# A change to a kernel

A Trainium2 kernel in raw Bass. Each change is traced through the code before it is run; then its result is given, and at the end why.

## The inputs

The reference program's inputs, by name, type and shape:

~~~text
L0_attn_x: float32 [4, 1024, 128]
L0_attn_w_in: float32 [128, 128]
L0_attn_log_lambda: float32 [128]
L0_attn_w_out: float32 [128, 128]
L0_attn_D_skip: float32 [128]
L0_attn_ln1_g: float32 [128]
L0_attn_ln1_b: float32 [128]
L0_attn_ln2_g: float32 [128]
L0_attn_ln2_b: float32 [128]
L0_attn_w1: float32 [256, 128]
L0_attn_b1: float32 [256]
L0_attn_w2: float32 [128, 256]
L0_attn_b2: float32 [128]
L0_ffn_router_w: float32 [128, 64]
L0_ffn_shared_gate_w: float32 [128, 64]
L0_ffn_shared_up_w: float32 [128, 64]
L0_ffn_shared_down_w: float32 [64, 128]
L0_ffn_expert_gate_k: float32 [64, 128, 64]
L0_ffn_expert_up_k: float32 [64, 128, 64]
L0_ffn_expert_down_k: float32 [64, 64, 128]
L1_ffn_router_w: float32 [32, 128]
L1_ffn_router_bias: float32 [32]
L1_ffn_gate_w: float32 [32, 128, 128]
L1_ffn_up_w: float32 [32, 128, 128]
L1_ffn_down_w: float32 [32, 128, 128]
L1_ffn_sgate_w: float32 [512, 128]
L1_ffn_sup_w: float32 [512, 128]
L1_ffn_sdown_w: float32 [128, 512]
~~~

## The kernel

This version passes the check below. Parts that the changes do not touch are left out, as marked.

~~~python
import concourse.bass as bass
from concourse import mybir
from contextlib import ExitStack
P = 128
SEQS, T, D = 4, 1024, 128
CH = 512
NT = CH // P
HALVES = T // CH
CHUNKS = SEQS * HALVES
TILES = SEQS * T // P
E0, I0 = 64, 64
E1 = 32
M0 = E0 * I0 // P
M1 = E1
U0 = M0 + 1
U1 = M1 + 4
HEADS, HD = 16, 8
HG = HEADS // 4
# ... lines 19 to 24 stand in the diff
V_END = 9
S_IN, S_OUT, S_W1, S_W2, S_R0, S_R1 = 0, 128, 256, 512, 768, 832
# ... lines 27 to 38 left out
def order1(half):
    entries, s, total = [], 0, len(STEPS[half]) + TAIL
    for t in range(U1):
        if t < HG:
            entries.append(("stack", t))
        entries.append(("unit", t))
        while s < total and s * (U1 - 3) < (t - 1) * total:
# ... lines 46 to 52 left out
ORDER0 = [("unit", t) for t in range(U0)]
class Beside:
    def __init__(self, parts=iter(())):
        self.parts = parts
        self.due = next(parts, None)
    def after(self, unit):
        while self.due is not None and self.due <= unit:
            self.due = next(self.parts, None)
def two_layers(nc, x, weights0, weights1, small, vectors, bias1, constants, x1, out):
    F, R, I = mybir.dt.float32, mybir.dt.float32r, mybir.dt.int32
    ALU, ACT, AX = mybir.AluOpType, mybir.ActivationFunctionType, mybir.AxisListType
    ctx = ExitStack()
    with ctx:
        def sb(name, shape, dt=F):
# ... lines 67 to 69 left out
        x_ln = sb("x_ln", [P, NT, D])
        x_res = sb("x_res", [P, NT, D])
        w_hi = sb("w_hi", [P, U1, 3, P], R)
        w_lo = sb("w_lo", [P, U1, 3, P], R)
        stage = sb("stage", [P, RING, 3 * P])
# ... lines 75 to 79 left out
        router_hi = sb("router_hi", [P, E0 + E1], R)
        router_lo = sb("router_lo", [P, E0 + E1], R)
        onehot1 = sb("onehot1", [2 * E1, E1], R)
        sel = sb("sel", [P, 4, P], R)
        sel0_keys = sb("sel0_keys", [P, E0 * I0], R)
        sel0 = sel0_keys
# ... lines 86 to 92 left out
        x2 = x2_flat.rearrange("p (t d) -> p t d", t=NT)
        prob = work[:, :].rearrange("p (a j t) -> p a j t", a=2, j=4)
        values = sb("values", [P, HALVES * NT, HEADS, VW])
        xn = sb("xn", [P, NT, D])
        rows = sb("rows", [P, NT, D])
# ... lines 98 to 103 left out
        cst = sb("cst", [P, C_SEL])
# ... lines 105 to 113 left out
        aff = sb("aff", [P, NT, E0])
        scores1 = sb("scores1", [P, NT, E1 + 4])
        picked = sb("picked", [P, NT, E0])
# ... lines 117 to 119 left out
        ident = cst[:, C_ID:C_ID + P]
        ps = ctx.enter_context(nc.psum_tensor("ps", [P, 8, 512], F))
# ... lines 122 to 124 left out
        whi_done = [sem("whi_done0"), sem("whi_done1")]
        wlo_done = [sem("wlo_done0"), sem("wlo_done1")]
        setup_act, setup_dve = sem("setup_act"), sem("setup_dve")
        v_step = sem("v_step")
        waited_dve, waited_pool, waited_sp = map(sem, ("waited_dve", "waited_pool", "waited_sp"))
        names = ("norm_done xn_done pe_xt xhi_done xlo_done pe_logits pe_mask mask_rows mask_done "
                 "y_done pe_gt x_new").split()
        L = [{n: sem(f"{n}{i}") for n in names} for i in range(2)]
        unit = "pe_g pe_u pe_m gate_act gate_done prod_done hid_done hhi_done hlo_done pe_down".split()
        N = [{n: sem(f"{n}{i}") for n in unit} for i in range(2)]
        u0_done, pe_ut, u_done, pe_up, v_done, y_scan = map(sem, "u0_done pe_ut u_done pe_up v_done y_scan".split())
        pe_z, z_done, pe_zt, h0_done, pe_ht, h_done = map(sem, "pe_z z_done pe_zt h0_done pe_ht h_done".split())
        pe_f, relu_done, pe_z2, z2_done, pe_z2t, s_done = map(sem, "pe_f relu_done pe_z2 z2_done pe_z2t s_done".split())
        aff_exp = sem("aff_exp")
        logit_done, score_exp, val_done, y_tanh = map(sem, "logit_done score_exp val_done y_tanh".split())
# ... lines 140 to 142 left out
        def nth(b, half, per_chunk, k):
            return b * (HALVES * per_chunk) + (half * per_chunk + k)
# ... lines 145 to 148 left out
        def causal_after(half, s):
            before = 2 * sum(diagonal(0, k) for _, k in STEPS[0]) * half
            return before + 2 * sum(diagonal(half, k) for _, k in STEPS[half][:s + 1])
# ... lines 152 to 154 left out
        UNITS, MASKED, ORDER = (U0, U1), (M0, M1), ((ORDER0, ORDER0), ORDER1)
        def slot(layer, half, t):
            return (half * UNITS[layer] + t) % 2
        STAGE_USES = [(U0 + RING - 1 - r) // RING for r in range(RING)]
        def staged(layer, t):
            r = (t + layer * U0) % RING
            return r, 16 * (t // RING + 1) if not layer else 16 * ((t + U0) // RING + 1)
        block = ctx.enter_context(nc.Block())
        @block.sync
        def _(sp):
            def tiles(dram, b, half):
                return dram.rearrange("(t p) d -> p t d", p=P)[:, bass.ds(b * (2 * NT) + half * NT, NT), :]
            def load_ln(src, b, half):
                sp.dma_start(x_ln[:, :, :], tiles(src, b, half)).then_inc(s_xln, 16)
            def load_units(layer, src):
                for t in range(UNITS[layer]):
                    if t >= RING:
                        sp.wait_ge(wlo_done[layer], t - RING + 1)
                    elif layer:
                        sp.wait_ge(wlo_done[0], U0 - RING + t + 1)
                    r, _ = staged(layer, t)
                    sp.dma_start(stage[:, r, :], src[t, :, :]).then_inc(s_stage[r], 16)
# ... lines 177 to 179 left out
            def load_res(src, b, half):
                sp.dma_start(x_res[:, :, :], tiles(src, b, half)).then_inc(s_xres, 16)
            def next_ln(layer, b, half, src, next_b, next_half):
                wait_alone(L[layer]["xn_done"], nth(b, half, 1, 1))
                load_ln(src, next_b, next_half)
            def store(layer, b, half, dst):
                wait_alone(L[layer]["x_new"], nth(b, half, 1, 1))
                sp.dma_start(tiles(dst, b, half), x_res[:, :, :]).then_inc(s_store[layer], 16)
                wait_alone(s_store[layer], 16 * nth(b, half, 1, 1))
            def rows(layer, src, dst, last_loads, units):
                load_res(src, 0, 0)
                next_ln(layer, 0, 0, src, 0, 1)
                with sp.Fori(0, SEQS - 1) as b:
                    next_ln(layer, b, 1, src, b + 1, 0)
                    store(layer, b, 0, dst)
                    load_res(src, b, 1)
                    next_ln(layer, b + 1, 0, src, b + 1, 1)
                    store(layer, b, 1, dst)
                    load_res(src, b + 1, 0)
                last_loads()
                store(layer, SEQS - 1, 0, dst)
                load_res(src, SEQS - 1, 1)
                units()
                store(layer, SEQS - 1, 1, dst)
            sp.dma_start(cst[:, :], constants[:, 0:C_SEL]).then_inc(s_small, 16)
            load_ln(x, 0, 0)
            sp.dma_start(vec[:, :], vectors).then_inc(s_small, 16)
            sp.dma_start(sel_raw[:, :], constants[:, C_SEL:C_END]).then_inc(s_small, 16)
            sp.dma_start(small_sb[:, :], small).then_inc(s_small, 16)
            sp.dma_start(bias_sb[:, :], bias1.partition_broadcast(P)).then_inc(s_small, 16)
            load_units(0, weights0)
            rows(0, x, x1, lambda: next_ln(0, SEQS - 1, 1, x1, 0, 0), lambda: load_units(1, weights1))
            rows(1, x1, out, lambda: None, lambda: None)
        @block.scalar
        def _(act):
            act.wait_ge(s_small, 80)
            nc.scalar.activation(lam[:, 0:1], vec[:, V_LL:V_LL + 1], ACT.Exp, scale=-1.0).then_inc(setup_act, 1)
            nc.scalar.activation(sel[:, :, :].rearrange("p a b -> p (a b)"), sel_raw[:, :], ACT.Copy).then_inc(setup_act, 1)
            nc.scalar.activation(onehot1[:, :], cst[0:2 * E1, C_OH1:C_OH1 + E1], ACT.Copy).then_inc(setup_act, 1)
            def split_hi(layer, t):
                r, count = staged(layer, t)
                act.wait_ge(s_stage[r], count)
                if layer and t < U0:
# ... lines 223 to 228 stand in the diff
                                                scale=rstd[:, 1, t:t + 1])
                last.then_inc(done, 1)
            def prelude0(b, half):
                c = L[0]
                def at(k, per=1):
                    return nth(b, half, per, k)
# ... lines 235 to 273 stand in the diff
                c = L[1]
                def at(k, per=1):
                    return nth(b, half, per, k)
                yield 6
                act.wait_ge(c["norm_done"], at(1))
                normalise(x_ln, xn, c["xn_done"])
                yield 8
                act.wait_ge(c["pe_xt"], at(1))
                nc.scalar.activation(x_hi[:, half, :], ps[:, A_BANK, :], ACT.Copy).then_inc(c["xhi_done"], 1)
                yield 15
                act.wait_ge(logit_done, at(1))
                nc.scalar.activation(aff[:, :, 0:E1], aff[:, :, 0:E1], ACT.Exp).then_inc(score_exp, 1)
# ... lines 286 to 292 stand in the diff
                    act.wait_ge(n["hid_done"], nth(b, half, units, t + 1))
                    if not first or t >= 2:
# ... lines 295 to 302 left out
                for kind, t in ORDER[layer][half]:
                    if kind == "unit":
                        a = slot(layer, half, t)
                        act.wait_ge(n["pe_g"], nth(b, half, units, t + 1))
                        if not first or t >= 2:
                            act.wait_ge(n["hid_done"], nth(b, half, units, t - 1))
                        nc.scalar.activation(gate[:, a, :], ps[:, 2 * pair_of(layer, half, kind, t), :],
                                             ACT.Tanh if layer else ACT.Silu,
                                             scale=0.5 if layer else 1.0).then_inc(n["gate_act"], 1)
                        if not first or t >= 1:
                            hi(t - 1)
# ... lines 314 to 321 stand in the diff
                                             ACT.Copy).then_inc(q_done, 1)
                    elif t < len(STEPS[half]):
                        step, c0 = STEP0[half] + t, first_col(half, STEPS[half][t][1])
                        for p in range(2):
                            act.wait_ge(pe_s, b * (2 * ALL_STEPS) + 2 * step + p + 1)
                            if (not first or t >= 2) and p == 0:
                                act.wait_ge(pe_pv, b * ALL_STEPS + step - 1)
                            bank = 2 * pair_of(layer, half, kind, t, p)
                            nc.scalar.activation(prob[:, step % 2, 2 * p:2 * p + 2, c0:CH], ps[:, bank:bank + 2, c0:CH],
                                                 ACT.Exp, scale=HD ** -0.5).then_inc(exp_done, 1)
                if final:
# ... lines 333 to 349 stand in the diff
            chunk(1, SEQS - 1, 1, Beside(), final=True)
        @block.vector
        def _(dve):
# ... lines 353 to 360 left out
            def norm(src, done, first, second, third):
                yield first
                for t in range(NT):
                    last = nc.vector.bn_stats(stats[:, t, :], src[:, t, :])
                link_alone(last)
                for t in range(NT):
                    last = nc.vector.bn_aggr(mv[:, t, :], stats[:, t, :])
                link(last)
                link(nc.vector.tensor_scalar(var[:, :], mv[:, :, 1], LN_EPS, None, ALU.add))
                yield second
                link(nc.vector.tensor_scalar(rstd[:, 0, :].bitcast(I), var[:, :].bitcast(I), -0.5, 1597463007.0,
                                             ALU.mult, ALU.add))
                for i in range(3):
                    y, y2 = rstd[:, i % 2, :], rstd[:, (i + 1) % 2, :]
                    link(nc.vector.tensor_tensor(newton[:, :], y, y, ALU.mult))
                    if i == 1:
                        yield third
                    link(nc.vector.scalar_tensor_tensor(out=newton[:, :], in0=newton[:, :], scalar=-0.5, in1=var[:, :],
                                                        op0=ALU.mult, op1=ALU.mult))
                    link(nc.vector.scalar_tensor_tensor(out=y2, in0=newton[:, :], scalar=1.5, in1=y,
                                                        op0=ALU.add, op1=ALU.mult))
                nc.vector.scalar_tensor_tensor(out=shift[:, :], in0=mv[:, :, 0], scalar=-1.0, in1=rstd[:, 1, :],
                                               op0=ALU.mult, op1=ALU.mult).then_inc(done, 1)
            def spread(a, n):
                return a.unsqueeze(2).to_broadcast([P, NT, n])
            def bank_rows(bank):
                return ps[:, bank, :].rearrange("p (t d) -> p t d", t=NT)
            def mask_rows(neg, experts, c):
# ... lines 389 to 391 left out
                nc.vector.tensor_tensor(msk[:, :, experts:2 * experts], neg, msk[:, :, 0:experts],
                                        ALU.subtract).then_inc(c["mask_rows"], 1)
            def prelude0(b, half):
                c = L[0]
# ... lines 396 to 453 stand in the diff
                c = L[1]
                def at(k, per=1):
# ... lines 456 to 462 stand in the diff
                                        ALU.subtract).then_inc(c["xlo_done"], 1)
                yield 14
                dve.wait_ge(c["pe_logits"], at(1))
                lg = aff[:, :, 0:E1]
                link(nc.vector.tensor_tensor(lg, ps[:, A_BANK, 0:NT * E1].rearrange("p (t e) -> p t e", t=NT),
                                             bias_sb[:, :].unsqueeze(1).to_broadcast([P, NT, E1]), ALU.add))
                link(nc.vector.tensor_reduce(rsum[:, 0, :], lg, AX.X, ALU.max))
                nc.vector.tensor_tensor(lg, lg, spread(rsum[:, 0, :], E1), ALU.subtract).then_inc(logit_done, 1)
                yield 15
                dve.wait_ge(score_exp, at(1))
                link(nc.vector.tensor_reduce(rsum[:, 0, :], lg, AX.X, ALU.add))
                link(nc.vector.reciprocal(rsum[:, 1, :], rsum[:, 0, :]))
                link_alone(nc.vector.tensor_tensor(scores1[:, :, 0:E1], lg, spread(rsum[:, 1, :], E1), ALU.mult))
                yield 16
                for t in range(NT):
                    last = nc.vector.max(top8[:, t, :], scores1[:, t, 0:E1])
                link(last)
                link_alone(nc.vector.memset(top8[:, :, 4:8], -1.0))
                yield 17
                for t in range(NT):
                    last = nc.vector.match_replace(aff[:, t, 0:E1 + 4], top8[:, t, :], scores1[:, t, :], -2.0)
                link(last)
                yield 18
                pk = picked[:, :, 0:E1]
                link(nc.vector.scalar_tensor_tensor(out=pk, in0=aff[:, :, 0:E1], scalar=0.0, in1=scores1[:, :, 0:E1],
                                                    op0=ALU.max, op1=ALU.subtract))
                link(nc.vector.tensor_reduce(rsum[:, 0, :], pk, AX.X, ALU.add))
# ... lines 490 to 502 stand in the diff
                    nc.vector.scalar_tensor_tensor(out=g_t[:, :], in0=g_t[:, :], scalar=1.0, in1=ps[:, Y_BANK, :],
                                                   op0=ALU.add, op1=ALU.mult).then_inc(c["y_done"], 1)
                def residual(k):
                    dve.wait_ge(c["pe_gt"], nth(b, half, 1, k))
                    dve.wait_ge(s_xres, 16 * nth(b, half, 1, k + layer * CHUNKS))
                    link(nc.vector.scalar_tensor_tensor(
                        out=rows[:, :, :].rearrange("p t d -> p (t d)"),
                        in0=s_rows[:, half if k else 1 - half, :, :].rearrange("p t d -> p (t d)"), scalar=0.5 if layer else 1.0,
                        in1=ps[:, A_BANK, :], op0=ALU.mult, op1=ALU.mult))
                    nc.vector.tensor_tensor(x_res[:, :, :], x_res[:, :, :], rows[:, :, :], ALU.add).then_inc(c["x_new"], 1)
                def hidden(t):
                    a = slot(layer, half, t)
                    bank = 2 * pair_of(layer, half, "unit", t)
# ... lines 516 to 526 left out
                    if not first or t >= 2:
                        dve.wait_ge(n["hlo_done"], nth(b, half, units, t - 1))
                    other = ps[:, M_BANK if t < masked else bank + 1, :]
                    if layer:
                        ins = nc.vector.scalar_tensor_tensor(out=hd, in0=g, scalar=0.5, in1=other, op0=ALU.mult, op1=ALU.mult)
# ... lines 532 to 551 stand in the diff
                                              ps[:, 2 * pair_of(layer, half, kind, t) + 1, :]).then_inc(k_done, 1)
                    else:
# ... lines 554 to 556 left out
                        if last_of_group(half, t - 3):
# ... lines 558 to 560 left out
                            link(nc.vector.reciprocal(rden[:, :, :], o[:, :, :, HD]))
                            nc.vector.tensor_tensor(
                                s_rows[:, half, :, g * 32:(g + 1) * 32].rearrange("p t (j c) -> p t j c", j=4),
                                o[:, :, :, 0:HD], rden[:, :, :].unsqueeze(3).to_broadcast([P, NT, 4, HD]),
                                ALU.mult).then_inc(so_done, 1)
                if final:
# ... lines 567 to 569 left out
                beside.after(units)
            dve.wait_ge(s_small, 80)
            nc.vector.memset(scores1[:, :, E1:E1 + 4], -1.0)
            nc.vector.memset(values[:, :, :, HD:VW], 1.0)
# ... lines 574 to 586 stand in the diff
                    state.update(n=before, b=b * per_sequence)
                    chunk(layer, b, 1, Beside(pre(b + 1, 0)))
                    chunk(layer, b + 1, 0, Beside(pre(b + 1, 1)))
                if state["n"] - before != per_sequence:
                    raise ValueError(f"layer {layer}: {state['n'] - before} steps a sequence")
# ... lines 592 to 601 stand in the diff
        def _(pool):
            def chunk(layer, b, half, first=False, final=False):
                n, units = N[layer], UNITS[layer]
                def lo(t):
                    a = slot(layer, half, t)
                    pool.wait_ge(n["hhi_done"], nth(b, half, units, t + 1))
                    if not first or t >= 2:
                        pool.wait_ge(n["pe_down"], nth(b, half, units, t - 1))
# ... lines 610 to 617 stand in the diff
                            pool.wait_ge(exp_done, b * (2 * ALL_STEPS) + 2 * step + p + 1)
                            pool.sem_inc(waited_pool, 1)
                            part = prob[:, step % 2, 2 * p:2 * p + 2, c0:c0 + P]
                            nc.gpsimd.affine_select(out=part, in_=part, compare_op=ALU.is_ge, fill=0.0, base=0,
                                                    pattern=[[0, 2], [1, P]], channel_multiplier=-1)\
# ... lines 623 to 633 stand in the diff
                    chunk(layer, b, 1)
                    chunk(layer, b + 1, 0)
                chunk(layer, SEQS - 1, 1, final=True)
        @block.tensor
        def _(pe):
            mm = nc.tensor.matmul
            def transposes(bank, src, done):
                for t in range(NT):
                    last = nc.tensor.transpose(ps[:, bank, t * P:(t + 1) * P], src(t), ident)
# ... lines 643 to 660 left out
                a_read[:] = [reader]
            def prelude0(b, half):
# ... lines 663 to 709 stand in the diff
                c = L[1]
                def at(k, per=1):
                    return nth(b, half, per, k)
                yield 7
                pe.wait_ge(c["xn_done"], at(1))
                use_a((c["xlo_done"], at(1)))
                transposes(A_BANK, lambda t: xn[:, t, :], c["pe_xt"])
                yield 14
                use_a((logit_done, at(1)))
                logits(E1, E0, half).then_inc(c["pe_logits"], 1)
                yield 21
                pe.wait_ge(c["mask_rows"], at(1))
                use_a((c["mask_done"], at(1)))
                transposes(A_BANK, lambda t: msk[:, t, :], c["pe_mask"])
            def pair_readers(layer, b, half):
                n = N[layer]
                for kind, t in ORDER[layer][half]:
                    if kind == "unit":
                        yield ((n["prod_done"], nth(b, half, MASKED[layer], t + 1)) if t < MASKED[layer] else
                               (n["hid_done"], nth(b, half, UNITS[layer], t + 1)),)
                    elif kind == "stack":
# ... lines 731 to 734 left out
            def chunk(layer, b, half, beside, first=False, final=False):
                n, c, units, masked = N[layer], L[layer], UNITS[layer], MASKED[layer]
                before = [()] * 2 if first else list(pair_readers(layer, *((b, 0) if half else (b - 1, 1))))[-2:]
                readers = iter(before + list(pair_readers(layer, b, half)))
                def pair(kind, t, p=0):
                    for waited in next(readers):
                        pe.wait_ge(*waited)
                    return 2 * pair_of(layer, half, kind, t, p)
                def down(t):
                    a, w = slot(layer, half, t), t % units
                    pe.wait_ge(n["hlo_done"], nth(b, half, units, t + 1))
                    split3(ps[:, Y_BANK, :], w_hi[:, w, 2, :], w_lo[:, w, 2, :], h_hi[:, a, :], h_lo[:, a, :],
# ... lines 747 to 751 left out
                    pe.wait_ge(c["y_done"], nth(b, half, 1, k))
                    transposes(A_BANK, lambda t: g_t[:, t * P:(t + 1) * P], c["pe_gt"])
# ... lines 754 to 759 stand in the diff
                    if k == 0 and g > 0:
                        pe.wait_ge(o_done, nth(b, half, HG, g))
                    for j in range(4):
                        last = mm(ps[32 * j:32 * j + VW, O_BANK, c0:CH], values[:, k, 4 * g + j, :],
                                  prob[:, step % 2, j, c0:CH], start=k == 0, stop=k == NT * (half + 1) - 1)
                    last.then_inc(pe_pv, 1)
                def rest_of_unit(t):
                    if t == 2 and not first:
                        pe.wait_ge(c["y_done"], nth(b, half, 1, 0))
                    if t >= 2 or not first:
                        down(t - 2)
                    if t < masked:
                        if t == 0:
                            pe.wait_ge(c["mask_done"], nth(b, half, 1, 1))
                        if not first or t >= 1:
                            pe.wait_ge(n["hid_done"], nth(b, half, units, t))
                        if layer == 0:
                            last = mm(ps[:, M_BANK, :], sel0[:, t * P:(t + 1) * P], mask_t[:, half, :], start=True, stop=True)
                        else:
                            last = mm(ps[:, M_BANK, :], onehot1[:, t:t + 1].to_broadcast([2 * E1, P]),
                                      mask_t[0:2 * E1, half, :], start=True, stop=True)
                        last.then_inc(n["pe_m"], 1)
                    if t == 2 and not first:
                        gate_rows(0)
                    beside.after(t)
                xh, xl = x_hi[:, half, :], x_lo[:, half, :]
                rest = None
                for kind, t in ORDER[layer][half]:
                    if rest is not None and (kind != "step" or t >= len(STEPS[half])):
                        rest_of_unit(rest)
                        rest = None
                    if kind == "unit":
                        if first:
                            pe.wait_ge(wlo_done[layer], t + 1)
                        bank = pair(kind, t)
                        split3(ps[:, bank, :], w_hi[:, t, 0, :], w_lo[:, t, 0, :], xh, xl, True, True).then_inc(n["pe_g"], 1)
# ... lines 796 to 803 stand in the diff
                            mm(ps[:, bank + which, :], sel[r, 2 * which, :], xh[r, :], start=True, stop=False)
                            last = mm(ps[:, bank + which, :], sel[r, 2 * which + 1, :], xl[r, :], start=False, stop=True)
                        last.then_inc(pe_stack, 1)
                    else:
                        if t < len(STEPS[half]):
# ... lines 809 to 813 left out
                            for p in range(2):
                                if p == 1:
                                    if rest is not None:
# ... lines 817 to 820 left out
                                bank = pair(kind, t, p)
# ... lines 822 to 833 left out
                if rest is not None:
                    rest_of_unit(rest)
                if final:
                    down(units - 2)
                    down(units - 1)
# ... lines 839 to 846 stand in the diff
                chunk(0, b + 1, 0, Beside(prelude0(b + 1, 1)))
            a_read[:] = [(L[0]["x_new"], CHUNKS - 1)]
            chunk(0, SEQS - 1, 1, Beside(prelude1(0, 0)), final=True)
            pe.wait_ge(setup_act, 3)
            a_read.clear()
            chunk(1, 0, 0, Beside(prelude1(0, 1)), first=True)
            with pe.Fori(0, SEQS - 1) as b:
                chunk(1, b, 1, Beside(prelude1(b + 1, 0)))
                chunk(1, b + 1, 0, Beside(prelude1(b + 1, 1)))
            chunk(1, SEQS - 1, 1, Beside(), final=True)
def _pairs():
    table = {}
    for layer, orders in enumerate(((ORDER0, ORDER0), ORDER1)):
        i = 0
        for half, order in enumerate(orders):
            for kind, t in order:
                uses = 0 if kind == "step" and t >= len(STEPS[half]) else 2 if kind == "step" else 1
                for p in range(uses):
                    table[layer, half, kind, t, p] = i % 2
# ... lines 866 to 869 left out
def pair_of(layer, half, kind, t, p=0):
    return PAIRS[layer, half, kind, t, p]
# ... lines 872 to 879 left out
def _constants():
# ... lines 881 to 884 left out
    c[k, C_OH0 + k % E0] = 1.0
# ... lines 886 to 891 left out
def kernel(**inputs):
    import numpy as np
    import concourse.bacc as bacc
    from concourse.bass_utils import run_bass_kernel_spmd
    a = {k: np.asarray(v) for k, v in inputs.items()}
    def pairs(w):
        return w.reshape(M0, 2, P, I0).transpose(0, 2, 1, 3).reshape(M0, P, P)
# ... lines 899 to 901 left out
    ], U0)
    S = U1 - M1
# ... lines 904 to 907 left out
    ], U1)
# ... lines 909 to 915 left out
    arrays = {
        "x_dram": a["L0_attn_x"].reshape(SEQS * T, D), "weights0_dram": w0, "weights1_dram": w1,
# ... lines 918 to 922 left out
    args = [nc.dram_tensor(k, v.shape, mybir.dt.from_np(v.dtype), kind="ExternalInput").ap() for k, v in arrays.items()]
    out = nc.dram_tensor("out_dram", (SEQS * T, D), mybir.dt.float32, kind="ExternalOutput").ap()
    x1 = nc.dram_tensor("x1_dram", (SEQS * T, D), mybir.dt.float32, kind="Internal").ap()
    two_layers(nc, *args, x1, out)
    r = run_bass_kernel_spmd(nc, [arrays], core_ids=[0])
    return r.results[0]["out_dram"].reshape(SEQS, T, D)
~~~

## The check

Each version is built for the chip and then run in the instruction-level simulator with its race detector on. The run must end, and the outputs must be finite and agree with the reference within bounds. A version can fail by a data race, a semaphore race, a deadlock, NaN or inf, wrong values, a read of memory that it has not written, or a refusal by the build. The simulator fills memory that was never written with NaN and refuses most reads of bytes that still belong to an earlier tile.

## Change 1, to the kernel above

~~~diff
--- before.py
+++ after.py
@@ -19,6 +19,7 @@
 VW = HD + 1
 LN_EPS = 1e-5
 RING = 4
+AHEAD = 12
 C_ID, C_OH0, C_OH1, C_SEL = 0, 128, 192, 224
 C_END = 224 + 4 * P
 V_LL, V_D, V_G1, V_B1, V_G2, V_B2, V_FB, V_B = 0, 1, 2, 3, 4, 5, 6, 8
@@ -223,6 +224,8 @@
                     act.wait_ge(N[0]["pe_down"], nth(SEQS - 1, 1, U0, t + 1))
                 nc.scalar.activation(w_hi[:, t, :, :].rearrange("p a b -> p (a b)"), stage[:, r, :],
                                      ACT.Copy).then_inc(whi_done[layer], 1)
+            def splits(layer, ahead):
+                return lambda t: split_hi(layer, t + ahead) if 0 <= t + ahead < UNITS[layer] else None
             def normalise(src, dst, done):
                 for t in range(NT):
                     last = nc.scalar.activation(dst[:, t, :], src[:, t, :], ACT.Identity, bias=shift[:, t:t + 1],
@@ -235,39 +238,39 @@
                 yield 3
                 act.wait_ge(c["norm_done"], at(1, 3))
                 normalise(x_ln, xn, c["xn_done"])
-                yield 6
+                yield 7
                 act.wait_ge(c["pe_xt"], at(1))
                 nc.scalar.activation(x_hi[:, half, :], ps[:, A_BANK, :], ACT.Copy).then_inc(c["xhi_done"], 1)
-                yield 8
+                yield 9
                 act.wait_ge(c["norm_done"], at(2, 3))
                 normalise(xn, rows, u0_done)
-                yield 9
+                yield 10
                 act.wait_ge(c["pe_logits"], at(1))
                 nc.scalar.activation(aff[:, :, :].rearrange("p t e -> p (t e)"), ps[:, A_BANK, 0:NT * E0], ACT.Exp,
                                      scale=-1.0).then_inc(aff_exp, 1)
-                yield 10
+                yield 11
                 act.wait_ge(pe_ut, at(1))
                 nc.scalar.activation(u_t, ps[:, B_BANK, :], ACT.Identity, bias=vec[:, V_B1:V_B1 + 1],
                                      scale=vec[:, V_G1:V_G1 + 1]).then_inc(u_done, 1)
-                yield 12
+                yield 13
                 act.wait_ge(pe_up, at(1))
                 nc.scalar.activation(v_t, ps[:, A_BANK, :], ACT.Copy, scale=lam[:, 2:3]).then_inc(v_done, 1)
-                yield 20
+                yield 21
                 act.wait_ge(c["norm_done"], at(3, 3))
                 normalise(x2, rows, h0_done)
-                yield 22
+                yield 23
                 act.wait_ge(pe_ht, at(1))
                 nc.scalar.activation(v_t, ps[:, B_BANK, :], ACT.Identity, bias=vec[:, V_B2:V_B2 + 1],
                                      scale=vec[:, V_G2:V_G2 + 1]).then_inc(h_done, 1)
-                yield 23
+                yield 25
                 act.wait_ge(c["pe_mask"], at(1))
                 nc.scalar.activation(mask_t[:, half, :], ps[:, A_BANK, :], ACT.Copy).then_inc(c["mask_done"], 1)
-                yield 25
+                yield 27
                 for i, bank in enumerate((A_BANK, B_BANK)):
                     act.wait_ge(pe_f, at(i + 1, 2))
                     nc.scalar.activation(relu[:, i, :], ps[:, bank, :], ACT.Relu,
                                          bias=vec[:, V_FB + i:V_FB + i + 1]).then_inc(relu_done, 1)
-                yield 27
+                yield 29
                 act.wait_ge(pe_z2, at(1))
                 nc.scalar.activation(z_t, ps[:, A_BANK, :], ACT.Identity, bias=vec[:, V_B:V_B + 1]).then_inc(z2_done, 1)
             def prelude1(b, half):
@@ -286,7 +289,7 @@
                 yield 22
                 act.wait_ge(c["pe_mask"], at(1))
                 nc.scalar.activation(mask_t[0:2 * E1, half, :], ps[0:2 * E1, A_BANK, :], ACT.Copy).then_inc(c["mask_done"], 1)
-            def chunk(layer, b, half, beside, first=False, final=False, next_weights=False):
+            def chunk(layer, b, half, beside, first=False, final=False, split=None):
                 n, c, units = N[layer], L[layer], UNITS[layer]
                 def hi(t):
                     a = slot(layer, half, t)
@@ -314,8 +317,8 @@
                         if not first and t == 1:
                             experts_out(0)
                         beside.after(t)
-                        if next_weights and t >= 3:
-                            split_hi(1, t - 3)
+                        if split is not None:
+                            split(t)
                     elif kind == "stack":
                         act.wait_ge(pe_stack, nth(b, half, HG, t + 1))
                         nc.scalar.activation(q_stack[:, t, :], ps[:, 2 * pair_of(layer, half, kind, t), :],
@@ -333,17 +336,17 @@
                     hi(units - 1)
                     experts_out(1)
                 beside.after(units)
-            for t in range(U0):
+            first_prelude = Beside(prelude0(0, 0))
+            for t in range(AHEAD):
                 split_hi(0, t)
-            Beside(prelude0(0, 0)).after(U0)
-            chunk(0, 0, 0, Beside(prelude0(0, 1)), first=True)
+                first_prelude.after(3 * t)
+            first_prelude.after(U0)
+            chunk(0, 0, 0, Beside(prelude0(0, 1)), first=True, split=splits(0, AHEAD))
             with act.Fori(0, SEQS - 1) as b:
                 chunk(0, b, 1, Beside(prelude0(b + 1, 0)))
                 chunk(0, b + 1, 0, Beside(prelude0(b + 1, 1)))
-            chunk(0, SEQS - 1, 1, Beside(prelude1(0, 0)), final=True, next_weights=True)
-            for t in range(U0 - 3, U1):
-                split_hi(1, t)
-            chunk(1, 0, 0, Beside(prelude1(0, 1)), first=True)
+            chunk(0, SEQS - 1, 1, Beside(prelude1(0, 0)), final=True, split=splits(1, -3))
+            chunk(1, 0, 0, Beside(prelude1(0, 1)), first=True, split=splits(1, U0 - 3))
             with act.Fori(0, SEQS - 1) as b:
                 chunk(1, b, 1, Beside(prelude1(b + 1, 0)))
                 chunk(1, b + 1, 0, Beside(prelude1(b + 1, 1)))
@@ -396,58 +399,58 @@
                 def at(k, per=1):
                     return nth(b, half, per, k)
                 def ln2():
-                    yield 4
+                    yield 5
                     dve.wait_ge(c["xn_done"], at(1))
-                    yield from norm(xn, c["norm_done"], 4, 5, 7)
+                    yield from norm(xn, c["norm_done"], 5, 6, 8)
                 yield 0
                 dve.wait_ge(s_xln, 16 * at(1))
                 yield from norm(x_ln, c["norm_done"], 0, 1, 2)
                 second = Beside(ln2())
-                yield 4
-                second.after(4)
                 yield 5
                 second.after(5)
                 yield 6
+                second.after(6)
+                yield 7
                 dve.wait_ge(c["xhi_done"], at(1))
                 nc.vector.tensor_tensor(x_lo[:, half, :], ps[:, A_BANK, :], x_hi[:, half, :].bitcast(F),
                                         ALU.subtract).then_inc(c["xlo_done"], 1)
-                yield 7
-                second.after(7)
-                yield 9
+                yield 8
+                second.after(8)
+                yield 10
                 dve.wait_ge(aff_exp, at(1))
                 link(nc.vector.tensor_scalar(picked[:, :, :], aff[:, :, :], 1.0, None, ALU.add))
-                yield 10
+                yield 11
                 link_alone(nc.vector.reciprocal(aff[:, :, :], picked[:, :, :]))
-                yield 11
+                yield 12
                 for t in range(NT):
                     last = nc.vector.max(top8[:, t, :], aff[:, t, :])
                 link_alone(last)
-                yield 12
+                yield 13
                 dve.wait_ge(v_done, at(1))
                 if half:
                     link(nc.vector.tensor_copy(carry[:, :], y_t[:, CH - 1:CH]))
                 nc.vector.tensor_tensor_scan(y_t, lam[:, 0:1].to_broadcast([P, CH]), v_t,
                                              carry[:, 0:1] if half else 0.0, ALU.mult, ALU.add).then_inc(y_scan, 1)
-                yield 13
+                yield 14
                 for t in range(NT):
                     last = nc.vector.match_replace(picked[:, t, :], top8[:, t, :], aff[:, t, :], -1.0)
                 link(last)
-                yield 14
+                yield 15
                 dve.wait_ge(pe_z, at(1))
                 nc.vector.scalar_tensor_tensor(out=z_t, in0=u_t, scalar=vec[:, V_D:V_D + 1], in1=ps[:, B_BANK, :],
                                                op0=ALU.mult, op1=ALU.add).then_inc(z_done, 1)
-                yield 15
+                yield 16
                 link(nc.vector.scalar_tensor_tensor(out=picked[:, :, :], in0=picked[:, :, :], scalar=0.0,
                                                     in1=aff[:, :, :], op0=ALU.max, op1=ALU.subtract))
                 link(nc.vector.tensor_reduce(rsum[:, 0, :], picked[:, :, :], AX.X, ALU.add))
                 link(nc.vector.tensor_scalar(rsum[:, 1, :], rsum[:, 0, :], -1e-9, None, ALU.add))
-                yield 16
+                yield 17
                 dve.wait_ge(pe_zt, at(1))
                 link(nc.vector.tensor_tensor(x2, xn[:, :, :], bank_rows(A_BANK), ALU.add))
-                yield from norm(x2, c["norm_done"], 17, 18, 19)
-                yield 20
+                yield from norm(x2, c["norm_done"], 18, 19, 20)
+                yield 22
                 mask_rows(picked[:, :, :], E0, c)
-                yield 28
+                yield 30
                 dve.wait_ge(pe_z2t, at(1))
                 nc.vector.tensor_tensor(s_rows[:, half, :, :], x2, bank_rows(B_BANK), ALU.add).then_inc(s_done, 1)
             def prelude1(b, half):
@@ -456,7 +459,7 @@
                     return nth(b, half, per, k)
                 yield 3
                 dve.wait_ge(s_xln, 16 * at(1 + CHUNKS))
-                yield from norm(x_ln, c["norm_done"], 3, 4, 5)
+                yield from norm(x_ln, c["norm_done"], 4, 5, 6)
                 yield 8
                 dve.wait_ge(c["xhi_done"], at(1))
                 nc.vector.tensor_tensor(x_lo[:, half, :], ps[:, A_BANK, :], x_hi[:, half, :].bitcast(F),
@@ -490,13 +493,18 @@
                 link(nc.vector.tensor_scalar(rsum[:, 1, :], rsum[:, 0, :], -1e-12, None, ALU.min))
                 yield 19
                 mask_rows(pk, E1, c)
-            def split_lo(layer, t):
-                dve.wait_ge(whi_done[layer], t + 1)
-                r, _ = staged(layer, t)
-                nc.vector.tensor_tensor(w_lo[:, t, :, :].rearrange("p a b -> p (a b)"), stage[:, r, :],
-                                        w_hi[:, t, :, :].rearrange("p a b -> p (a b)").bitcast(F),
-                                        ALU.subtract).then_inc(wlo_done[layer], 1)
-            def chunk(layer, b, half, beside, first=False, final=False, next_weights=False):
+            def splits(ahead):
+                def split(t):
+                    t += ahead
+                    if not 0 <= t < U1:
+                        return
+                    dve.wait_ge(whi_done[1], t + 1)
+                    r, _ = staged(1, t)
+                    nc.vector.tensor_tensor(w_lo[:, t, :, :].rearrange("p a b -> p (a b)"), stage[:, r, :],
+                                            w_hi[:, t, :, :].rearrange("p a b -> p (a b)").bitcast(F),
+                                            ALU.subtract).then_inc(wlo_done[1], 1)
+                return split
+            def chunk(layer, b, half, beside, first=False, final=False, split=None):
                 n, c, units, masked = N[layer], L[layer], UNITS[layer], MASKED[layer]
                 def experts_out(k):
                     dve.wait_ge(y_tanh, nth(b, half, 1, k))
@@ -532,20 +540,20 @@
                     else:
                         ins = nc.vector.tensor_tensor(hd, g, other, ALU.mult)
                     ins.then_inc(n["hid_done"], 1)
-                if layer:
-                    dve.wait_ge(c["xn_done"], nth(b, half, 1, 1))
-                    nc.vector.tensor_copy(values[:, half * NT:(half + 1) * NT, :, 0:HD],
-                                          xn[:, :, :].rearrange("p t (h c) -> p t h c", c=HD)).then_inc(val_done, 1)
                 for kind, t in ORDER[layer][half]:
                     if kind == "unit":
                         hidden(t)
+                        if layer and t == 0:
+                            dve.wait_ge(c["xn_done"], nth(b, half, 1, 1))
+                            nc.vector.tensor_copy(values[:, half * NT:(half + 1) * NT, :, 0:HD],
+                                                  xn[:, :, :].rearrange("p t (h c) -> p t h c", c=HD)).then_inc(val_done, 1)
                         if layer and not first and t == 1:
                             experts_out(0)
-                        if not first and t == 3:
+                        if not first and t == (3 if layer else 4):
                             residual(0)
                         beside.after(t)
-                        if next_weights and t >= 4:
-                            split_lo(1, t - 4)
+                        if split is not None:
+                            split(t)
                     elif kind == "stack":
                         dve.wait_ge(pe_stack, nth(b, half, HG, t + 1))
                         nc.vector.tensor_copy(k_stack[:, t, half * CH:(half + 1) * CH],
@@ -574,13 +582,15 @@
             link(nc.vector.tensor_copy(router_hi[:, :], small_sb[:, S_R0:S_END]))
             nc.vector.tensor_tensor(router_lo[:, :], small_sb[:, S_R0:S_END], router_hi[:, :].bitcast(F),
                                     ALU.subtract).then_inc(setup_dve, 1)
-            nc.vector.tensor_copy(sel0[:, :].rearrange("p (e i) -> p e i", e=E0),
-                                  cst[:, C_OH0:C_OH0 + E0].unsqueeze(2).to_broadcast([P, E0, I0])).then_inc(setup_dve, 1)
             dve.wait_ge(setup_act, 1)
             link(nc.vector.tensor_scalar(lam[:, 1:2], lam[:, 0:1], 1.0, None, ALU.add))
             link(nc.vector.reciprocal(lam[:, 0:1], lam[:, 1:2]))
             nc.vector.tensor_scalar(lam[:, 2:3], lam[:, 0:1], -1.0, 1.0, ALU.mult, ALU.add).then_inc(setup_dve, 1)
-            Beside(prelude0(0, 0)).after(U0)
+            first_prelude = Beside(prelude0(0, 0))
+            first_prelude.after(8)
+            nc.vector.tensor_copy(sel0[:, :].rearrange("p (e i) -> p e i", e=E0),
+                                  cst[:, C_OH0:C_OH0 + E0].unsqueeze(2).to_broadcast([P, E0, I0])).then_inc(setup_dve, 1)
+            first_prelude.after(U0)
             def inner(layer, per_sequence, pre):
                 before = state["n"]
                 with dve.Fori(0, SEQS - 1) as b:
@@ -592,10 +602,8 @@
                 state.update(n=before + (SEQS - 1) * per_sequence, b=0)
             chunk(0, 0, 0, Beside(prelude0(0, 1)), first=True)
             inner(0, V0_STEPS, prelude0)
-            chunk(0, SEQS - 1, 1, Beside(prelude1(0, 0)), final=True, next_weights=True)
-            for t in range(U0 - 4, U1):
-                split_lo(1, t)
-            chunk(1, 0, 0, Beside(prelude1(0, 1)), first=True)
+            chunk(0, SEQS - 1, 1, Beside(prelude1(0, 0)), final=True, split=splits(-4))
+            chunk(1, 0, 0, Beside(prelude1(0, 1)), first=True, split=splits(U0 - 4))
             inner(1, V1_STEPS, prelude1)
             chunk(1, SEQS - 1, 1, Beside(), final=True)
         @block.gpsimd
@@ -610,8 +618,11 @@
                     nc.gpsimd.tensor_tensor(h_lo[:, a, :], hid[:, a, :], h_hi[:, a, :].bitcast(F),
                                             ALU.subtract).then_inc(n["hlo_done"], 1)
                 for kind, t in ORDER[layer][half]:
-                    if kind == "unit" and (not first or t >= 1):
-                        lo(t - 1)
+                    if kind == "unit":
+                        if not first or t >= 1:
+                            lo(t - 1)
+                        if layer == 0 and first and t + AHEAD < U0:
+                            split_lo(t + AHEAD)
                     elif kind == "step" and t < len(STEPS[half]) and diagonal(half, STEPS[half][t][1]):
                         step, c0 = STEP0[half] + t, first_col(half, STEPS[half][t][1])
                         for p in range(2):
@@ -623,11 +634,13 @@
                                 .then_inc(causal_done, 1)
                 if final:
                     lo(units - 1)
-            for t in range(U0):
+            def split_lo(t):
                 pool.wait_ge(whi_done[0], t + 1)
                 nc.gpsimd.tensor_tensor(w_lo[:, t, :, :].rearrange("p a b -> p (a b)"), stage[:, t % RING, :],
                                         w_hi[:, t, :, :].rearrange("p a b -> p (a b)").bitcast(F),
                                         ALU.subtract).then_inc(wlo_done[0], 1)
+            for t in range(AHEAD):
+                split_lo(t)
             for layer in range(2):
                 chunk(layer, 0, 0, first=True)
                 with pool.Fori(0, SEQS - 1) as b:
@@ -663,47 +676,47 @@
                 c = L[0]
                 def at(k, per=1):
                     return nth(b, half, per, k)
-                yield 5
+                yield 6
                 pe.wait_ge(c["xn_done"], at(1))
                 x_new = nth(b, half, 1, -1)
                 if not isinstance(x_new, int) or x_new > 0:
                     pe.wait_ge(c["x_new"], x_new)
                 transposes(A_BANK, lambda t: xn[:, t, :], c["pe_xt"])
-                yield 8
+                yield 9
                 pe.wait_ge(c["xlo_done"], at(1))
                 logits(E0, 0, half).then_inc(c["pe_logits"], 1)
-                yield 9
+                yield 10
                 pe.wait_ge(u0_done, at(1))
                 transposes(B_BANK, lambda t: rows[:, t, :], pe_ut)
-                yield 11
+                yield 12
                 pe.wait_ge(aff_exp, at(1))
                 pe.wait_ge(u_done, at(1))
                 mm(ps[:, A_BANK, :], small_sb[:, S_IN:S_IN + P], u_t, start=True, stop=True).then_inc(pe_up, 1)
-                yield 14
+                yield 15
                 pe.wait_ge(y_scan, at(1))
                 mm(ps[:, B_BANK, :], small_sb[:, S_OUT:S_OUT + P], y_t, start=True, stop=True).then_inc(pe_z, 1)
-                yield 16
+                yield 17
                 pe.wait_ge(z_done, at(1))
                 transposes(A_BANK, lambda t: z_t[:, t * P:(t + 1) * P], pe_zt)
-                yield 21
+                yield 22
                 pe.wait_ge(h0_done, at(1))
                 transposes(B_BANK, lambda t: rows[:, t, :], pe_ht)
-                yield 22
+                yield 24
                 pe.wait_ge(c["mask_rows"], at(1))
                 transposes(A_BANK, lambda t: msk[:, t, :], c["pe_mask"])
-                yield 24
+                yield 26
                 pe.wait_ge(c["mask_done"], at(1))
                 pe.wait_ge(h_done, at(1))
                 for i, bank in enumerate((A_BANK, B_BANK)):
                     mm(ps[:, bank, :], small_sb[:, S_W1 + i * P:S_W1 + (i + 1) * P], v_t,
                        start=True, stop=True).then_inc(pe_f, 1)
-                yield 26
+                yield 28
                 pe.wait_ge(relu_done, at(2, 2))
                 for i in range(2):
                     last = mm(ps[:, A_BANK, :], small_sb[:, S_W2 + i * P:S_W2 + (i + 1) * P], relu[:, i, :],
                               start=i == 0, stop=i == 1)
                 last.then_inc(pe_z2, 1)
-                yield 28
+                yield 30
                 pe.wait_ge(z2_done, at(1))
                 transposes(B_BANK, lambda t: z_t[:, t * P:(t + 1) * P], pe_z2t)
             def prelude1(b, half):
@@ -754,6 +767,8 @@
                 def values_product(s):
                     g, k = STEPS[half][s]
                     step, c0 = STEP0[half] + s, first_col(half, k)
+                    if s == 0:
+                        pe.wait_ge(val_done, nth(b, half, 1, 1))
                     pe.wait_ge(exp_done, b * (2 * ALL_STEPS) + 2 * step + 2)
                     if diagonal(half, k):
                         pe.wait_ge(causal_done, b * ALL_CAUSAL + causal_after(half, s))
@@ -796,8 +811,6 @@
                         split3(ps[:, bank + 1, :], w_hi[:, t, 1, :], w_lo[:, t, 1, :], xh, xl, True, True).then_inc(n["pe_u"], 1)
                         rest = t
                     elif kind == "stack":
-                        if t == 0:
-                            pe.wait_ge(val_done, nth(b, half, 1, 1))
                         bank = pair(kind, t)
                         r = slice(32 * t, 32 * t + 32)
                         for which in range(2):
@@ -839,8 +852,9 @@
                     gate_rows(1)
                 beside.after(units)
             pe.wait_ge(s_small, 80)
+            pe.wait_ge(setup_dve, 2)
+            Beside(prelude0(0, 0)).after(U0)
             pe.wait_ge(setup_dve, 3)
-            Beside(prelude0(0, 0)).after(U0)
             chunk(0, 0, 0, Beside(prelude0(0, 1)), first=True)
             with pe.Fori(0, SEQS - 1) as b:
                 chunk(0, b, 1, Beside(prelude0(b + 1, 0)))
~~~

### Trace

1. The hunks in order.
 - Constant `AHEAD = 12`.
 - Act: new `splits`. `prelude0` steps move later by one or two. `chunk` takes `split`. Layer 0 weight splits (`w_hi`, `whi_done[0]`) run 12 before chunk (0,0) and the rest inside it. Layer 1 splits run inside the two chunks at the layer border.
 - DVE: `prelude0` steps move, `prelude1` norm moves to 4, 5, 6, `splits` replaces `split_lo`. The `values` copy moves after `hidden(0)`. `residual(0)` moves to unit 4 in layer 0. The `sel0` copy moves behind step 8 of the first prelude, so `setup_dve` counts router, lam, sel0.
 - Pool: `split_lo` runs 12 times ahead, then at unit t for t + 12 < 33.
 - PE: `prelude0` steps move. The `val_done` wait moves from stack 0 to `values_product` with s == 0. `setup_dve` is waited at 2, then 3.
 - The sync engine has no hunk. Its lines are unchanged.

2. Constants: M0 = 64*64/128 = 32, U0 = 33, U1 = 36, CHUNKS = 8, RING = 4. ORDER0 is units 0 to 32 only.

3. `setup_dve`: do readers still get their data? Router is count 1, lam count 2, sel0 count 3. PE waits 2 before its prelude, whose logits read the router. `sel0` is read only in `rest_of_unit`, after the wait for 3. Act's `lam[:, 2:3]` read follows `pe_up`, which PE issues after its wait for 2. The DVE sel0 copy comes after step 8 of its prelude. Reaching there needs `xn_done` and `xhi_done`, hence PE's `transposes`, which need count 2 and not 3. No cycle arises here.

4. Startup on Act: `split_hi(0, t)` for t = 0 to 11, with `first_prelude.after(3 * t)` between. At t = 1, `after(3)` runs the step-3 part, waiting `norm_done`. DVE produces that from `s_xln` 16, whose load the sync engine issues before `load_units`. At t = 3, `after(9)` waits `pe_xt` and then `norm_done` 2. Neither depends on later weight splits. Pool splits 0 to 11 follow `whi_done[0]`. This part runs through, and `wlo_done[0]` reaches 12.

5. The sync engine at that time: `load_units(0, weights0)` waits `sp.wait_ge(wlo_done[layer], t - RING + 1)` for t >= 4. With `wlo_done[0]` = 12, tile 15 can be loaded (needs 12), and tile 16 needs 13. The last, tile 32, needs 29. Only after this whole loop comes `rows(0, x, x1, ...)`, which starts with `load_res(src, 0, 0)` and `next_ln(layer, 0, 0, src, 0, 1)`. That `next_ln` holds the second `load_ln`. In the old code all 33 splits preceded chunk (0,0) on Act and Pool, so this loop finished without any unit. Now it needs splits 12 to 28, which sit inside units 0 to 16.

6. Who needs the second `load_ln` early? DVE runs `chunk(0, 0, 0, Beside(prelude0(0, 1)), first=True)`. The generator begins with `yield 0`, then `dve.wait_ge(s_xln, 16 * at(1))`. With b = 0 and half = 1, `nth` gives 0 + (1*1 + 1) = 2, so the wait is for 32. `beside.after(0)` runs it at the end of DVE's unit 0, since `self.due` is 0. `s_xln` holds 16 from the first load. The other 16 comes from the `next_ln` of step 5, behind the whole of `load_units`.

7. Can Act and Pool go on without DVE far enough to free the sync engine? By hand, with `first=True`:
 - Unit 0. PE has `wlo_done` >= 1 and gives `pe_g`. DVE does `hidden(0)`, so `hid_done` = 1, then blocks on `s_xln` 32. Act does the gate, `after(0)` (its first step is 3, so nothing runs), then `split(0)`, which is `split_hi(0, 12)`: stage tile 12 is loaded already. Pool at unit 0 skips `lo` and does `split_lo(12)`. `wlo_done` = 13, and tile 16 goes out.
 - Unit 1. Act's gate needs no `hid_done` (t < 2). `hi(0)` waits `hid_done` 1, which is there. `split(1)` does tile 13. Pool does `lo(0)` on `hhi_done` 1 and then `split_lo(13)`. `wlo_done` = 14, and tile 17 goes out.
 - Unit 2. Act's gate waits `hid_done` for t - 1 = 1, satisfied. Then `hi(1)` waits `n["hid_done"]` at `nth(0, 0, 33, 2)` = 2. `hidden(1)` lies behind DVE's blocked wait, so Act stops before its `split(2)`. Pool's `lo(1)` waits `hhi_done` 2 and stops before `split_lo(14)`.
 `wlo_done[0]` stays at 14. The sync engine stands at tile 18, which needs 15.

8. The cycle: the sync engine waits for `wlo_done[0]` 15; Pool's `split_lo(14)` stands behind `lo(1)`; that needs Act's `hi(1)`; that needs DVE's `hidden(1)`; that stands behind `s_xln` 32; that is raised only by a load the sync engine issues after `load_units`. Could the omitted lines 177 to 179 issue the load? They stand between `load_units` and `load_res`, and `wait_alone` is used below without a printed definition. A second layer-norm load there would also duplicate the printed `next_ln(layer, 0, 0, src, 0, 1)`, and the counts of `s_xln` would no longer match `16 * at(1)`. So the printed sequence is the one that issues it. Each engine's stream runs in program order, and the Trainium skill states that engines synchronize only through semaphores, so nothing lets the sync engine skip ahead.

9. Remaining places, briefly. The `values` copy after `hidden(0)`: the first product waits `val_done`, so reads of new data are closed by that line. The old values of the half were last read by products of an earlier chunk; lines that order this are partly left out. Layer 1 splits run t - 3 and t + 30 on Act, covering 0 to 29 and 30 to 35. DVE runs t - 4 and t + 29, covering 0 to 28 and 29 to 35. Both are complete.

10. Weighing: the wait ring of step 8 lies in the first chunk and holds on every schedule, because each link is program order or a semaphore count with a single source. No data hazard in the printed lines is certain earlier. The forecast is that the run stops in unit 2 of the first chunk, with DVE on `s_xln`, the sync engine on `wlo_done[0]`, and Act on `hid_done`.

Verdict before the run: it deadlocks (chance of passing: 4 in 100).

### Result

The version deadlocked.

~~~text
DeadlockException: Deadlock detected!
simulate(): machine quiescent with 15 timeline(s) still parked — deadlock:
  Core 0: DVE waits for SP, SP waits for PL, PL waits for ACT, ACT waits for DVE.
  The program has branches, so an instruction said to be still to come may never run.
  Core 0: DVE is stuck at I-3721 (BNStats, kernel.py:367): s_xln (Sem101) is 16 and must be >= 32. SP I-123 (DMACopy, kernel.py:169) wo
~~~

## Trying a fix

Step 8's ring: s_xln is 16, DVE needs 32, while load_units blocks the second load_ln; issue it at tile AHEAD. The same slip recurs at the border: Act's splits(1, -3) at unit 3 awaits loads behind store's x_new 7, now produced in DVE's unit 4; shift Act by one.

~~~diff
--- before.py
+++ after.py
@@ -170,4 +170,6 @@
             def load_units(layer, src):
                 for t in range(UNITS[layer]):
+                    if not layer and t == AHEAD:
+                        next_ln(0, 0, 0, x, 0, 1)
                     if t >= RING:
                         sp.wait_ge(wlo_done[layer], t - RING + 1)
@@ -190,5 +192,6 @@
             def rows(layer, src, dst, last_loads, units):
                 load_res(src, 0, 0)
-                next_ln(layer, 0, 0, src, 0, 1)
+                if layer:
+                    next_ln(layer, 0, 0, src, 0, 1)
                 with sp.Fori(0, SEQS - 1) as b:
                     next_ln(layer, b, 1, src, b + 1, 0)
@@ -346,6 +349,6 @@
                 chunk(0, b, 1, Beside(prelude0(b + 1, 0)))
                 chunk(0, b + 1, 0, Beside(prelude0(b + 1, 1)))
-            chunk(0, SEQS - 1, 1, Beside(prelude1(0, 0)), final=True, split=splits(1, -3))
-            chunk(1, 0, 0, Beside(prelude1(0, 1)), first=True, split=splits(1, U0 - 3))
+            chunk(0, SEQS - 1, 1, Beside(prelude1(0, 0)), final=True, split=splits(1, -4))
+            chunk(1, 0, 0, Beside(prelude1(0, 1)), first=True, split=splits(1, U0 - 4))
             with act.Fori(0, SEQS - 1) as b:
                 chunk(1, b, 1, Beside(prelude1(b + 1, 0)))
~~~

Tiles 0 to 11 are loaded before the moved wait for xn_done 1, which needs only Act's first two splits, so s_xln reaches 32 without unit 1. At the border Act gives gate 4 before split 0, letting residual(0) raise x_new to 7. Splits still cover 0 to 28 and 29 to 35, and tile 31 is split before DVE's unit 3 wait. The remaining risk is a race in the moved prelude steps or in left-out lines; passing is more likely. Chance of passing: 80 in 100.

The patched version passed the check.

The run confirms that the patched version ends and passes; it was not run on a chip. The patch cures the ring. The border hunk rests on the printed order, and no run tested it alone. It starts Act's layer 1 splits one unit later; `residual(0)` back at unit 3 is another place. The forecast's "needs only Act's first two splits" is false: `normalise` also waits for DVE's `norm_done`.

## Why change 1 failed

The rule for the first ring comes from the code: each stream is in order, and only `load_ln` raises `s_xln`. Before the change, Act and Pool did all 33 splits ahead of the chunk, so the loads of layer 0's weights never depended on a unit. The Trainium skill's architecture page says that engines synchronize only through semaphores, so a chip would hang too (not run).

The same rule gives the border fault, by the order of the printed lines. That `hidden` waits for Act's gate is inferred, because its waits stand in the left-out lines 516 to 526. The first deadlock came earlier, so no run showed the border fault. Act's `split_hi(1, 0)` needs a load that the sync engine issues after `store(0, SEQS - 1, 0, dst)`. That store waits for `residual(0)`, which follows `hidden(4)`, and `hidden(4)` needs Act's gate of unit 4, behind that split. Before the change, `residual(0)` stood at unit 3, and Act's gate of unit 3 came ahead of the split.

The trace in hindsight. The forecast was right, and steps 5 to 8 decided it; they hold. Step 8 judged by inference that the left-out lines beside `load_units` issue no second layer-norm load. The message agrees with that but does not print those lines: the SP instruction it names, kernel.py:169, is the `sp.dma_start` of `load_ln`. Step 9 left the order of the `values` copy against earlier products open because lines are missing. The patched version keeps that copy where the change put it, and the race detector reported nothing there. The trace named no second fault. Step 9 counted which tiles the layer 1 splits cover, but did not follow what the first of them waits for once `residual(0)` moves to unit 4.

To carry over. When work done before a loop moves inside it, check the queue that feeds that work: any load queued behind the feed, and needed early in the loop by an engine the moved work waits on, closes a ring if the feed cannot finish without work that stands behind that engine's wait for the load. When a step moves later in the loop, check likewise whether the feed waits for that step and whether work that waits for the feed stands ahead of it.
